# Thinning the semaphore waits in the pipelined attention loop: deeper variance buffers and fewer DVE and PE waits

A Trainium2 kernel in raw Bass, reviewed for correctness before it was run.

## The reference

~~~python
import numpy as np
import jax
import jax.numpy as jnp
def _softmax(x, axis=-1):
    return jax.nn.softmax(x, axis=axis)
def _gelu(x):
    return jax.nn.gelu(x, approximate=True)
def _silu(x):
    return jax.nn.silu(x)
def _sigmoid(x):
    return jax.nn.sigmoid(x)
def _layernorm(x, axis=-1, eps=1e-05):
    m = jnp.mean(x, axis=axis, keepdims=True)
    v = jnp.var(x, axis=axis, keepdims=True)
    return (x - m) / jnp.sqrt(v + eps)
def _scatter_add(tgt, idx, src, axis=0):
    return tgt.at[idx].add(src)
def _segment_sum(src, seg, n):
    return jax.ops.segment_sum(src, seg, n)
kernel_name = 'mk_xattn_ffn_d1_seqx_r2_f5041a'
def setup_inputs(seed: int=0):
    np.random.seed(seed)
    _w = jnp.asarray
    def _rec_inputs():
        import jax
        import jax.numpy as jnp
        _rk = jax.random.key(seed)
        x = 7.22e-05 + 1 * jax.random.normal(jax.random.fold_in(_rk, 1), (64, 512, 512), jnp.float32)
        _lenS = 512 - jax.random.randint(jax.random.fold_in(_rk, 7), (64,), 0, max(1, 512 // 4) + 1, jnp.int32)
        _lenS2 = 77 - jax.random.randint(jax.random.fold_in(_rk, 8), (64,), 0, max(1, 77 // 4) + 1, jnp.int32)
        _ctx_1024P = jax.random.normal(jax.random.fold_in(_rk, 11), (64, 16, 512), jnp.float32)
        _ctx_1024c = jax.random.dirichlet(jax.random.fold_in(_rk, 511), 0.3 * jnp.ones((16,), jnp.float32), (64, 77))
        _ctx_1024t = jnp.einsum('bsk,bkd->bsd', _ctx_1024c, _ctx_1024P)
        _ctx_1024t = _ctx_1024t * jax.lax.rsqrt(jnp.mean(jnp.square(_ctx_1024t)) + 1e-12) * 0.953939
        ctx_1024 = 4.13588e-05 + 0.999923 * (_ctx_1024t + 0.3 * jax.random.normal(jax.random.fold_in(_rk, 611), (64, 77, 512), jnp.float32))
        return (x, ctx_1024)
    x, ctx_1024 = _rec_inputs()
    def _L0_xattn_setup():
        import jax, jax.numpy as jnp
        import numpy as np
        Q_HEADS, KV_HEADS, DIMS = (16, 4, 512)
        HEAD_DIM = DIMS // Q_HEADS
        GROUPS = Q_HEADS // KV_HEADS
        ROPE_BASE = 10000.0
        def rope(x):
            s, d = (x.shape[-2], x.shape[-1])
            inv_freq = 1.0 / ROPE_BASE ** (jnp.arange(0, d, 2, dtype=jnp.float32) / d)
            ang = jnp.arange(s, dtype=jnp.float32)[:, None] * inv_freq[None, :]
            cos, sin = (jnp.cos(ang), jnp.sin(ang))
            x1, x2 = (x[..., 0::2], x[..., 1::2])
            out = jnp.stack([x1 * cos - x2 * sin, x1 * sin + x2 * cos], axis=-1)
            return out.reshape(x.shape).astype(x.dtype)
        key = jax.random.key(seed)
        k1, k2, k3, k4, k5, k6 = jax.random.split(key, 6)
        B, S, E = (4, 1024, 512)
        q = jax.random.normal(k1, (B, S, E), dtype=jnp.float32)
        kv = jax.random.normal(k2, (B, S, E), dtype=jnp.float32)
        sc = 1.0 / np.sqrt(E)
        Wq = jax.random.normal(k3, (E, Q_HEADS, HEAD_DIM), dtype=jnp.float32) * sc
        Wk = jax.random.normal(k4, (E, KV_HEADS, HEAD_DIM), dtype=jnp.float32) * sc
        Wv = jax.random.normal(k5, (E, KV_HEADS, HEAD_DIM), dtype=jnp.float32) * sc
        Wo = jax.random.normal(k6, (HEAD_DIM, E), dtype=jnp.float32) / np.sqrt(HEAD_DIM)
        return {'q': q, 'kv': kv, 'Wq': Wq, 'Wk': Wk, 'Wv': Wv, 'Wo': Wo}
    _L0_xattn_all = _L0_xattn_setup()
    _L0_xattn_in = {k: v for k, v in _L0_xattn_all.items() if k in ('Wq', 'Wk', 'Wv', 'Wo')}
    del _L0_xattn_all
    def _L0_ffn_setup():
        import jax, jax.numpy as jnp
        import numpy as np
        IN_FEATURES = 512
        OUT_FEATURES = 512
        B, S = (8, 2048)
        key = jax.random.key(seed)
        kx, kw = jax.random.split(key)
        x = jax.random.normal(kx, (B, S, IN_FEATURES), dtype=jnp.float32)
        weight = jax.random.normal(kw, (OUT_FEATURES, IN_FEATURES), dtype=jnp.float32) * 0.1
        bias = jnp.zeros((OUT_FEATURES,), dtype=jnp.float32)
        return {'x': x, 'weight': weight, 'bias': bias}
    _L0_ffn_all = _L0_ffn_setup()
    _L0_ffn_in = {k: v for k, v in _L0_ffn_all.items() if k in ('weight', 'bias')}
    del _L0_ffn_all
    return {'x': x, 'ctx_1024': ctx_1024, 'L0_xattn_Wq': _L0_xattn_in['Wq'], 'L0_xattn_Wk': _L0_xattn_in['Wk'], 'L0_xattn_Wv': _L0_xattn_in['Wv'], 'L0_xattn_Wo': _L0_xattn_in['Wo'], 'L0_ffn_weight': _L0_ffn_in['weight'], 'L0_ffn_bias': _L0_ffn_in['bias']}
def reference(x, ctx_1024, L0_xattn_Wq, L0_xattn_Wk, L0_xattn_Wv, L0_xattn_Wo, L0_ffn_weight, L0_ffn_bias):
    import jax
    import jax.numpy as jnp
    def _L0_xattn_ref(q, kv, Wq, Wk, Wv, Wo):
        import jax, jax.numpy as jnp
        import numpy as np
        Q_HEADS, KV_HEADS, DIMS = (16, 4, 512)
        HEAD_DIM = DIMS // Q_HEADS
        GROUPS = Q_HEADS // KV_HEADS
        ROPE_BASE = 10000.0
        def rope(x):
            s, d = (x.shape[-2], x.shape[-1])
            inv_freq = 1.0 / ROPE_BASE ** (jnp.arange(0, d, 2, dtype=jnp.float32) / d)
            ang = jnp.arange(s, dtype=jnp.float32)[:, None] * inv_freq[None, :]
            cos, sin = (jnp.cos(ang), jnp.sin(ang))
            x1, x2 = (x[..., 0::2], x[..., 1::2])
            out = jnp.stack([x1 * cos - x2 * sin, x1 * sin + x2 * cos], axis=-1)
            return out.reshape(x.shape).astype(x.dtype)
        B, S, E = q.shape
        qh = jnp.einsum('bse,ehd->bshd', q, Wq)
        kh = jnp.einsum('bse,ehd->bshd', kv, Wk)
        vh = jnp.einsum('bse,ehd->bshd', kv, Wv)
        qh = qh.reshape(B, S, KV_HEADS, GROUPS, HEAD_DIM).transpose(0, 3, 2, 1, 4)
        kh = kh.transpose(0, 2, 1, 3)
        vh = vh.transpose(0, 2, 1, 3)
        qh = rope(qh)
        kh = rope(kh)
        scores = jnp.einsum('bghsd,bhad->bhsa', qh, kh)
        attn = jax.nn.softmax(scores / HEAD_DIM ** 0.5, axis=-1)
        out = jnp.einsum('bhsa,bhad->bhsd', attn, vh)
        out = out.mean(axis=1)
        return out @ Wo
    def _L0_ffn_ref(x, weight, bias):
        import jax, jax.numpy as jnp
        import numpy as np
        IN_FEATURES = 512
        OUT_FEATURES = 512
        B, S = (8, 2048)
        w_scale = jnp.mean(jnp.abs(weight))
        q_weight = jnp.sign(weight) * (jnp.abs(weight) > 0.5 * w_scale).astype(weight.dtype)
        i_scale = jnp.max(jnp.abs(x)) / 127.0
        q_input = jnp.clip(jnp.round(x / i_scale), -128.0, 127.0)
        out = jnp.einsum('bsk,ok->bso', q_input, q_weight) * w_scale * i_scale
        out = out + bias
        return out
    x = x + _L0_xattn_ref(_layernorm(x, axis=-1), ctx_1024, L0_xattn_Wq, L0_xattn_Wk, L0_xattn_Wv, L0_xattn_Wo)
    x = x + _L0_ffn_ref(_layernorm(x, axis=-1), L0_ffn_weight, L0_ffn_bias)
    return x
_drawn_inputs = setup_inputs
def setup_inputs(seed=0):
    import zlib
    import numpy as np
    out = dict(_drawn_inputs(seed))
    spreads = {'L0_ffn_bias': (0.0, 0.1)}
    factors = {}
    for name, (base, spread) in spreads.items():
        noise = np.random.default_rng([zlib.crc32(name.encode()), seed]).standard_normal(out[name].shape)
        drawn = base * np.exp(spread * noise) if base else spread * noise
        out[name] = jnp.asarray(drawn.astype(out[name].dtype))
    for name, factor in factors.items():
        out[name] = (out[name] * factor).astype(out[name].dtype)
    return out
~~~

## The kernel before

This version passed the check below.

Parts that the change does not touch are left out, as marked.

~~~python
from contextlib import ExitStack
import numpy as np
import concourse.bass as bass
from concourse import mybir
B, S, E = 64, 512, 512
CTX = 77
HEADS, GROUPS, D = 4, 4, 32
HD = HEADS * D
P = 128
EC = E // P
TPB = S // P
NP_ = B * TPB // 2
NT = B * TPB
SC = HEADS * CTX
VC = D + 2
CHUNKS = 3
CR = -(-SC // CHUNKS)
STARTS = [c * CR if (c + 1) * CR <= SC else SC - CR for c in range(CHUNKS)]
CROWS = B * CTX
CT = CROWS // P
CLAST = CROWS - CT * P
XS = 4
UN = 2 * XS
SLOTS = 16
KEPT = SLOTS
RING = SLOTS // XS
ZEROED = 5
BR = 9
CHEAD = 14
CTAIL = (CT - 6) // 4 * 4
GRP = NP_ // UN
PROJ, SCORE, VALUE, HEAD, RESID, STAT, RSTD = range(7)
EPS = 1e-5
MAGIC = float(12582912 + 0x6600)
HALF_OFFSET = 1536.0
ROPE_BASE = 10000.0
# ... lines 37 to 44 left out
def build(nc, x, ctx_in, wq, wk, wv, wo, fw, fb, ident_d, qcos_d, qsin_d, kcos_d, ksin_d, out):
    F32, F32R = mybir.dt.float32, mybir.dt.float32r
    F16, BF16 = mybir.dt.float16, mybir.dt.bfloat16
    ALU, ACT, AX = mybir.AluOpType, mybir.ActivationFunctionType, mybir.AxisListType
    SEGS = segments()
    K_DMAS, V_DMAS = HEADS, len(SEGS)
# ... lines 51 to 54 left out
    with stack:
        def sb(name, shape, dt=F32):
            return stack.enter_context(nc.sbuf_tensor(name, shape, dt))
        def pb(name):
            return stack.enter_context(nc.psum_tensor(name, [P, 512], F32))
        def sem(name):
            return stack.enter_context(nc.semaphore(name))
        k_scr = nc.dram_tensor("k_scr", (P, 2, CROWS), F32, kind="Internal").ap()
        v_scr = nc.dram_tensor("v_scr", (CROWS, HEADS, VC), F32, kind="Internal").ap()
        x_sb = sb("x_sb", [P, XS, TPB, E])
        x1_sb = sb("x1_sb", [P, SLOTS * TPB * E])
        xT_sb = sb("xT_sb", [P, 2, EC, P])
        q_sb = sb("q_sb", [P, 2 * HD])
        qa_sb = sb("qa_sb", [P, 2 * HD])
        qb_sb = sb("qb_sb", [P, 2 * HD])
        qT_sb = sb("qT_sb", [P, 2, 2 * P], F32R)
        e_sb = sb("e_sb", [P, 2, 2, SC])
        pT_sb = sb("pT_sb", [P, 2, CHUNKS * P])
        pv_sb = sb("pv_sb", [P, 2, HEADS, VC])
        pw_sb = sb("pw_sb", [P, 2, HEADS, D + 1])
        pw2_sb = sb("pw2_sb", [P, 2, 2, D + 1])
        o_sb = sb("o_sb", [P, 2, D + 1])
        ost_sb = sb("ost_sb", [P, 2, 2, 2, D], F32R)
        oT_sb = sb("oT_sb", [P, 2, P], F32R)
        sq_sb = sb("sq_sb", [P, E], BF16)
        k_blk = sb("k_blk", [P, 2, 2, SC])
        v_blk = sb("v_blk", [P, 2, CHUNKS, HEADS, VC])
        bn_sb = sb("bn_sb", [P, 2, 6])
        mv_sb = sb("mv_sb", [P, 2, 2])
        ve_sb = sb("ve_sb", [P, 2, 2])
        ve2_sb = sb("ve2_sb", [P, 2])
        negm = sb("negm", [P, UN, 2])
        rs_sb = sb("rs_sb", [P, UN, 2])
        mx_sb = sb("mx_sb", [P, 2, HEADS])
        rinv_sb = sb("rinv_sb", [P, 2, HEADS])
        mhalf = sb("mhalf", [P, 2])
        amax = sb("amax", [P, NT])
        ssq = sb("ssq", [P, NT])
        mean1 = sb("mean1", [P, NT])
        rs2 = sb("rs2", [P, NT])
        cols = sb("cols", [P, 8])
        row_sb = sb("row_sb", [1, P + 2])
        ident = sb("ident", [P, P])
        ident16 = sb("ident16", [P, P], F16)
        ones_sb = sb("ones_sb", [P, P])
        qcos = sb("qcos", [P, TPB, D])
        qsin = sb("qsin", [P, TPB, D])
        wqs = sb("wqs", [P, EC, HD])
        wst = sb("wst", [P, E], F32R)
# ... lines 104 to 110 left out
        def early(*shape):
            n = int(np.prod(shape))
            v = x1_sb[:, at[0]:at[0] + n]
            at[0] += n
# ... lines 115 to 215 left out
        def _(sp):
# ... lines 217 to 227 left out
            def ctx_load(j, n, rows=P):
                sp.wait_ge(cT_done, j + 1)
                sp.dma_start(ctx_sb[0:rows, n, :], ctx_rows[bass.ds((j + 4) * P, rows), :]).then_inc(c_in[n], 16)
            def kv_store(j, n):
                sp.wait_ge(klo_ready, j - 1)
                sp.wait_ge(v_copied, j + 1)
                sp.wait_ge(v_ready, j + 1)
                sp.dma_start(v_scr[bass.ds(j * P, P), :, :], v_sb[:, n % 2, :, :]).then_inc(v_out[n % 2], 16)
                sp.dma_start(k_scr[:, :, bass.ds((j - 2) * P, P)], kT_sb[:, n % 2, :, :])\
                  .then_inc(k_out[n % 2], 16)
# ... lines 238 to 282 left out
            def batch_step(b, k, g, load=True, store=True):
                at_least(sp, added_t, 4 * (b - XS) + 4)
                if load:
                    sp.dma_start(x_sb[:, k, :, :].rearrange("p t e -> p (t e)"),
                                 xv[bass.ds(b, 1)].rearrange("b p t e -> p (b t e)")).then_inc(x_in[k], 16)
                if store:
                    store_x1(b - XS, k, g - 1)
# ... lines 290 to 293 left out
            def kv_step(b, k):
                at_least(sp, sc_done_t, 4 * (b - 2) + 4)
                for h in range(HEADS):
                    sp.dma_start(k_blk[D * h:D * h + D, k % 2, :, CTX * h:CTX * h + CTX],
                                 k_scr[D * h:D * h + D, :, bass.ds(b * CTX, CTX)]).then_inc(k_in[k % 2], 16)
                at_least(sp, pv_done, 2 * (b - 2) + 2)
                for c, r, n, h, a in SEGS:
# ... lines 301 to 314 left out
            def result_out(g, k, b):
                sp.wait_ge(sum_done_t, (g * XS + k) * TPB + TPB)
                sp.dma_start(ov[bass.ds(b, 1)].rearrange("b p t e -> p (b t e)"),
                             x1_sb[:, bass.ds(x1_turn(g, k), TPB * E)]).then_inc(y_out[k], 16)
            def x1_back(g, k):
                sp.wait_ge(y_out[k], (g - RING) * 16 + 16)
                sp.dma_start(x1_sb[:, bass.ds(x1_turn(g, k), TPB * E)],
                             ov[bass.ds(g * XS + k - SLOTS, 1)].rearrange("b p t e -> p (b t e)"))\
                  .then_inc(x1_in[k], 16)
            for k in range(XS):
                sp.wait_ge(x1_out[k], 16 * RING + 16 * ((B - KEPT) // XS))
            LAG = 2
# ... lines 327 to 344 left out
        def _(pool):
# ... lines 346 to 348 left out
            pool.memset(v_blk[:, :, :, :, :], 0.0).then_inc(zeroed, 1)
            pool.memset(mhalf[:, :], -0.5).then_inc(zeroed, 1)
            pool.wait_ge(zeroed, ZEROED)
            def swapped(ap):
                return ap.rearrange("p (a b) -> p a b", b=2)[:, :, ::-1]
            def ctx_step(j, n):
                pool.wait_ge(k_mul, 2 * j + 2)
                at_least(pool, kT_done, j - 1)
                pool.tensor_tensor(kr_sb[:, n, :].rearrange("p (a b) -> p a b", b=2),
                                   ka_sb[:, n, :].rearrange("p (a b) -> p a b", b=2),
                                   swapped(kb_sb[:, n, :]), ALU.add).then_inc(kr_ready, 1)
            ctx_step(0, 0)
            ctx_step(1, 1)
            with pool.Fori(1, (CT + 1) // 2) as g:
                for n in range(2):
                    ctx_step(g * 2 + n, n)
            if (CT + 1) % 2:
                ctx_step(CT, 0)
            pool.wait_ge(qtable_in, 32)
            def step(i, k, g):
                proj, score, value, head, resid, stat, rstd = (stage(i, k, g, lag) for lag in range(RSTD + 1))
                if head:
                    j, kj, gj = head
                    pool.wait_ge(rinv_ready, j + 1)
                    pool.tensor_tensor(pw_sb[:, :, :, :].rearrange("p t h d -> p (t h) d"),
                                       pv_sb[:, :, :, 0:D + 1].rearrange("p t h d -> p (t h) d"),
                                       rinv_sb[:, :, :].rearrange("p t h -> p (t h)").unsqueeze(2)
                                       .broadcast_to([P, 2 * HEADS, D + 1]), ALU.mult).then_inc(o_part, 1)
                if rstd:
                    j, kj, gj = rstd
                    pool.wait_ge(var_ready, j + 1)
                    pool.tensor_tensor(rs2[:, bass.ds(2 * j, 2)], ve2_sb[:, :], mhalf[:, :], ALU.pow)\
                        .then_inc(rs2_ready, 1)
                if head:
                    j, kj, gj = head
                    pool.wait_ge(o_part, 2 * j + 1)
                    pool.tensor_tensor(pw2_sb[:, :, :, :], pw_sb[:, :, 0:2, :], pw_sb[:, :, 2:4, :],
                                       ALU.add).then_inc(o_part, 1)
                if score:
                    j, kj, gj = score
                    pool.wait_ge(stats_ready, 2 * j + 2)
                    pool.tensor_tensor(rs_sb[:, kj, :], ve_sb[:, kj % 2, :], mhalf[:, :], ALU.pow)\
                        .then_inc(rs_ready, 1)
                if head:
                    j, kj, gj = head
                    pool.wait_ge(o_part, 2 * j + 2)
                    pool.tensor_tensor(o_sb[:, :, :], pw2_sb[:, :, 0, :], pw2_sb[:, :, 1, :],
                                       ALU.add).then_inc(o_ready, 1)
                    at_least(pool, oT_done, j)
                    pool.tensor_tensor(ost_sb[:, :, :, 0, :],
                                       pw2_sb[:, :, 0, 0:D].unsqueeze(2).broadcast_to([P, 2, 2, D]),
                                       pw2_sb[:, :, 1, 0:D].unsqueeze(2).broadcast_to([P, 2, 2, D]),
                                       ALU.add).then_inc(o_ready, 1)
                    pool.wait_ge(o_ready, 2 * j + 2)
                    pool.tensor_tensor(ost_sb[:, :, :, 1, :],
                                       o_sb[:, :, 0:D].unsqueeze(2).broadcast_to([P, 2, 2, D]),
                                       ost_sb[:, :, :, 0, :].bitcast(F32), ALU.subtract).then_inc(ost_ready, 1)
                    pool.tensor_tensor(mean1[:, bass.ds(2 * j, 2)], o_sb[:, :, D], negm[:, kj, :],
                                       ALU.subtract).then_inc(mean_ready, 1)
                if proj:
                    j, kj, gj = proj
                    at_least(pool, qT_done, j)
                    pool.wait_ge(q_copied, j + 1)
                    half = slice(2 * (kj % 2), 2 * (kj % 2) + 2)
                    for table, dst in ((qcos, qa_sb), (qsin, qb_sb)):
                        pool.tensor_tensor(dst[:, :].rearrange("p (t h d) -> p t h d", t=2, h=HEADS),
                                           q_sb[:, :].rearrange("p (t h d) -> p t h d", t=2, h=HEADS),
                                           table[:, half, :].unsqueeze(2).broadcast_to([P, 2, HEADS, D]),
                                           ALU.mult).then_inc(rope_mul, 1)
                    pool.wait_ge(rope_mul, 2 * j + 2)
                    pool.tensor_tensor(qa_sb[:, :].rearrange("p (a b) -> p a b", b=2),
                                       qa_sb[:, :].rearrange("p (a b) -> p a b", b=2),
                                       swapped(qb_sb[:, :]), ALU.add).then_inc(qr_ready, 1)
            steps(pool, step)
        @block.scalar
        def _(act):
# ... lines 425 to 464 left out
            def step(i, k, g):
# ... lines 466 to 480 left out
                if score:
                    j, kj, gj = score
                    act.wait_ge(qT_done, j + 1)
                    if resid:
                        act.wait_ge(oT_done, resid[0] + 1)
                    at_least(act, sc_done_t, 2 * j)
                    act.activation(qT_sb[:, 0, :], bank[3][:, 0:2 * P], ACT.Copy).then_inc(qT_copied, 1)
                if resid:
                    j, kj, gj = resid
                    act.wait_ge(oT_done, j + 1)
                    at_least(act, y_done_t, 2 * j)
                    act.activation(oT_sb[:, :, :].rearrange("p t r -> p (t r)"), bank[3][:, 2 * P:4 * P],
                                   ACT.Copy).then_inc(oT_copied, 1)
                if value:
                    j, kj, gj = value
                    act.wait_ge(rs_ready, j + 1)
                    for t in range(2):
                        act.wait_ge(sub_done_t, 2 * j + t + 1)
                        act.activation(e_sb[:, kj % 2, t, :], e_sb[:, kj % 2, t, :], ACT.Exp,
                                       scale=rs_sb[:, kj, t:t + 1]).then_inc(exp_done_t, 1)
                if proj:
                    j, kj, gj = proj
                    act.wait_ge(q_done, j + 1)
                    at_least(act, rope_mul, 2 * j)
                    act.activation(q_sb[:, :], bank[2][:, 0:2 * HD], ACT.Copy).then_inc(q_copied, 1)
                if value:
                    j, kj, gj = value
                    for t in range(2):
# ... lines 509 to 511 left out
                        act.activation(pT_sb[0:CR, t, :], bank[6 + t][0:CR, 0:CHUNKS * P],
                                       ACT.Copy).then_inc(pT_copied_t, 1)
                if stat:
                    j, kj, gj = stat
                    act.wait_ge(added_t, 2 * j + 2)
                    for t in range(2):
                        at_least(act, sq_done, 2 * j + t)
                        act.activation(sq_sb[:, :], x1_at(kj, gj, t), ACT.Square,
                                       accum_out=ssq[:, bass.ds(2 * j + t, 1)]).then_inc(sq_done, 1)
            steps(act, step)
            act.wait_ge(scale_ready, 1)
            act.wait_ge(mean_ready, NP_)
            def quantise(g, k, back):
                j = g * XS + k
# ... lines 526 to 528 left out
                for t in range(2):
                    act.activation(qm_sb[:, 0, t, :], x1_sb[:, bass.ds(x1_turn(g, k) + t * E, E)], ACT.Copy,
                                   bias=MAGIC, scale=stat_of(rs2, j, t, back)).then_inc(quant_01, 1)
            def scale_out(g, k, back):
                j = g * XS + k
# ... lines 534 to 551 left out
        def _(dve):
# ... lines 553 to 560 left out
            dve.wait_ge(ident_in, 16)
            dve.tensor_scalar(wo_t[0:D, 0:D], ident[0:D, 0:D], wo_m[0:D, 0:1], None, ALU.mult).then_inc(wo_ready, 1)
            then(dve.tensor_scalar(woc[:, :], wo4[:, :], 1.0 / HEADS, wo_m[:, 0:1], ALU.mult, ALU.subtract))
            then(dve.tensor_copy(wst[:, :], woc[:, :]))
# ... lines 565 to 569 left out
            def ctx_step(j, n, g, rows=P):
                dve.wait_ge(k_copied, j + 1)
                at_least(dve, kr_ready, j - 1)
                for table, dst in ((kcos, ka_sb), (ksin, kb_sb)):
                    row = table[0:rows, bass.ds(j, 1), :]
                    dve.tensor_tensor(dst[0:rows, n, :].rearrange("p (h d) -> p h d", h=HEADS),
                                      ks_sb[0:rows, n, :].rearrange("p (h d) -> p h d", h=HEADS),
                                      row.broadcast_to([rows, HEADS, D]), ALU.mult).then_inc(k_mul, 1)
                dve.wait_ge(v_copied, j + 1)
                dve.tensor_tensor(vw_sb[0:rows, n, :, :], v_sb[0:rows, n, :, 0:D],
                                  wbar[0:rows, :].unsqueeze(1).broadcast_to([rows, HEADS, D]),
                                  ALU.mult).then_inc(kv_read, 1)
                dve.wait_ge(kv_read, j + 1)
                at_least(dve, v_out[n], 16 * g)
                dve.tensor_reduce(v_sb[0:rows, n, :, D:D + 1].rearrange("p h a -> p (h a)"),
                                  vw_sb[0:rows, n, :, :], AX.X, ALU.add).then_inc(v_ready, 1)
            def low_keys(j, n, rows=P):
                dve.wait_ge(kT_copied, j + 1)
                dve.tensor_tensor(kT_r[:, n, 1, 0:rows], bank[4 + n][:, 0:rows], kT_sb[:, n, 0, 0:rows],
                                  ALU.subtract).then_inc(klo_ready, 1)
            wq_groups = [wq_sb[:, :, :, g, :].rearrange("p c h d -> p (c h) d") for g in range(GROUPS)]
            wq_sum = wqs[:, :, :].rearrange("p c (h d) -> p (c h) d", h=HEADS)
            for j in range(CHEAD):
# ... lines 593 to 595 left out
                if j == 5:
                    dve.wait_ge(wq_in, 16)
                    then(dve.tensor_tensor(wq_sum, wq_groups[0], wq_groups[1], ALU.add))
                elif j == 6:
                    then(dve.tensor_tensor(wq_sum, wq_sum, wq_groups[2], ALU.add))
                elif j == 7:
                    dve.tensor_tensor(wq_sum, wq_sum, wq_groups[3], ALU.add).then_inc(wq_summed, 1)
                elif j == 8:
                    dve.wait_ge(fw_in, 16)
                    dve.tensor_reduce(cols[:, 0:1], fw_sb.rearrange("p c k -> p (c k)"), AX.X, ALU.add,
                                      apply_absolute_value=True).then_inc(fsum_ready, 1)
                elif j == 9:
                    then(dve.tensor_reduce(rcol[:, 0:3], ident[0:BR, 0:BR].rearrange("p (a b) -> p a b", a=3),
                                           AX.X, ALU.add))
                    then(dve.tensor_reduce(rcol[:, 3:6], ident[0:BR, 0:BR].rearrange("p (a b) -> p b a", a=3),
                                           AX.X, ALU.add))
                    dve.wait_ge(fb_in, 16 * BR)
                    then(dve.tensor_copy(bpart16, fbias))
                elif j == 10:
                    then(dve.tensor_scalar(brow[:, :], bpart16, rcol[:, 3:4], None, ALU.mult))
                    then(dve.tensor_tensor(fbias, fbias, bpart16, ALU.subtract))
                elif j == 11:
                    then(dve.tensor_copy(bpart16, fbias))
                    then(dve.scalar_tensor_tensor(out=brow[:, :], in0=bpart16, scalar=rcol[:, 4:5], in1=brow[:, :],
                                                  op0=ALU.mult, op1=ALU.add))
                elif j == 12:
                    then(dve.tensor_tensor(fbias, fbias, bpart16, ALU.subtract))
                    then(dve.scalar_tensor_tensor(out=brow[:, :], in0=fbias, scalar=rcol[:, 5:6], in1=brow[:, :],
                                                  op0=ALU.mult, op1=ALU.add))
            with dve.Fori(CHEAD // 2, CTAIL // 2) as g:
                for n in range(2):
                    ctx_step(g * 2 + n, n, g)
                    low_keys(g * 2 + n - 2, n)
            for j in range(CTAIL, CT + 3):
                if j <= CT:
                    ctx_step(j, j % 2, j // 2, P if j < CT else CLAST)
                low_keys(j - 2, j % 2, P if j - 2 < CT else CLAST)
                o = j - CTAIL
                if o == 0:
                    dve.wait_ge(fsum_done, 2)
                    dve.wait_ge(wq_mean, 1)
                    then(dve.tensor_scalar(wq_m[:, :], bank[6][:, 0:HD], 1.0 / E, None, ALU.mult))
                    dve.tensor_tensor(wqs[:, :, :], wqs[:, :, :], wq_m[:, :].unsqueeze(1).broadcast_to([P, EC, HD]),
                                      ALU.subtract).then_inc(wq_centred, 1)
                    then(dve.tensor_scalar(cols[:, 1:2], bank[6][:, HD:HD + 1], 1.0 / (E * E), None, ALU.mult))
                    then(dve.tensor_scalar(cols[:, 2:3], cols[:, 1:2], 0.5, None, ALU.mult))
                    then(dve.tensor_scalar(cols[:, 3:4], cols[:, 1:2], -0.5, None, ALU.mult))
                    then(dve.tensor_copy(ident16[:, :], ident[:, :]))
                if o < EC:
                    then(dve.tensor_scalar(fpos[:, o, :], fw_sb[:, o, :], cols[:, 2:3], None, ALU.is_gt))
                    then(dve.tensor_scalar(fneg[:, o, :], fw_sb[:, o, :], cols[:, 3:4], None, ALU.is_lt))
                    dve.tensor_tensor(w16[:, o, :], fpos[:, o, :], fneg[:, o, :], ALU.subtract).then_inc(f_tern, 1)
            def step(i, k, g):
                proj, score, value, head, resid, stat, rstd = (stage(i, k, g, lag) for lag in range(RSTD + 1))
                if rstd:
                    j, kj, gj = rstd
                    at_least(dve, rs2_ready, j)
                    dve.wait_ge(sq_done, 2 * j + 2)
                    dve.tensor_scalar(ve2_sb[:, :], ssq[:, bass.ds(2 * j, 2)], 1.0 / E, EPS, ALU.mult, ALU.add)\
                       .then_inc(var_ready, 1)
                if proj:
                    j, kj, gj = proj
                    dve.wait_ge(x_in[kj // 2], gj * 16 + 16)
                    dve.bn_stats(bn_sb[:, 0, :], x_sb[:, kj // 2, 2 * (kj % 2), :]).then_inc(bn_step, 1)
                if head:
                    j, kj, gj = head
                    dve.wait_ge(pv_copied, j + 1)
                    dve.reciprocal(rinv_sb[:, :, :], pv_sb[:, :, :, D + 1]).then_inc(rinv_ready, 1)
                if proj:
                    j, kj, gj = proj
                    dve.bn_stats(bn_sb[:, 1, :], x_sb[:, kj // 2, 2 * (kj % 2) + 1, :]).then_inc(bn_step, 1)
                    dve.wait_ge(bn_step, 2 * j + 2)
                if stat:
                    j, kj, gj = stat
                    dve.wait_ge(added_t, 2 * j + 2)
                    dve.tensor_reduce(amax[:, bass.ds(2 * j, 2)],
                                      x1_at(kj, gj).rearrange("p (t e) -> p t e", t=2), AX.X, ALU.max,
                                      apply_absolute_value=True).then_inc(amax_done, 1)
                if proj:
                    j, kj, gj = proj
                    for t in range(2):
                        dve.bn_aggr(mv_sb[:, t, :], bn_sb[:, t, :]).then_inc(mv_ready, 1)
                    at_least(dve, rs_ready, j - 1)
                    dve.wait_ge(mv_ready, 2 * j + 2)
                    dve.tensor_scalar(ve_sb[:, kj % 2, :], mv_sb[:, :, 1], float(D), D * EPS, ALU.mult, ALU.add)\
                       .then_inc(stats_ready, 1)
                    dve.tensor_scalar(negm[:, kj, :], mv_sb[:, :, 0], -1.0, None, ALU.mult)\
                       .then_inc(stats_ready, 1)
                if score:
                    j, kj, gj = score
                    dve.wait_ge(qT_copied, j + 1)
                    if resid:
                        dve.wait_ge(oT_copied, resid[0] + 1)
                    dve.tensor_tensor(qT_sb[:, 1, :], bank[3][:, 0:2 * P], qT_sb[:, 0, :].bitcast(F32),
                                      ALU.subtract).then_inc(qlo_ready, 1)
                if resid:
                    j, kj, gj = resid
                    if kj % 2 == 0:
                        dve.wait_ge(x1_out[kj // 2], gj * 16 + 16)
                    for t in range(2):
                        dve.wait_ge(y_done_t, 2 * j + t + 1)
                        dve.scalar_tensor_tensor(out=x1_at(kj, gj, t), in0=x_sb[:, kj // 2, 2 * (kj % 2) + t, :],
                                                 scalar=negm[:, kj, t:t + 1], in1=bank[t][:, :],
                                                 op0=ALU.add, op1=ALU.add).then_inc(added_t, 1)
                if score:
                    j, kj, gj = score
                    at_least(dve, pT_done_t, 2 * (j - 2) + 2)
                    for t in range(2):
                        dve.wait_ge(sc_done_t, 2 * j + t + 1)
                        dve.tensor_reduce(mx_sb[:, t, :], bank[4 + t][:, 0:SC].rearrange("p (h a) -> p h a", h=HEADS),
                                          AX.X, ALU.max).then_inc(mx_ready, 1)
                    for t in range(2):
                        dve.wait_ge(mx_ready, 2 * j + t + 1)
                        dve.tensor_tensor(e_sb[:, kj % 2, t, :].rearrange("p (h a) -> p h a", h=HEADS),
                                          bank[4 + t][:, 0:SC].rearrange("p (h a) -> p h a", h=HEADS),
                                          mx_sb[:, t, :].unsqueeze(2).broadcast_to([P, HEADS, CTX]),
                                          ALU.subtract).then_inc(sub_done_t, 1)
            steps(dve, step)
            done[0] = 0
            def mids(ins):
                done[0] += 1
                ins.then_inc(mid, 1)
                dve.wait_ge(mid, done[0])
            dve.wait_ge(amax_done, NP_)
            dve.wait_ge(rs2_ready, NP_)
            mids(dve.tensor_tensor(st_a, amax[:, :], rs2[:, :], ALU.mult))
            dve.tensor_reduce(cols[:, 2:3], st_a, AX.X, ALU.max).then_inc(scale_T, 1)
            dve.wait_ge(scale_row, 1)
            dve.tensor_reduce(row_sb[0:1, 0:1], bank[0][0:1, 0:P], AX.X, ALU.max).then_inc(scale_B, 1)
            dve.wait_ge(scale_row, 2)
            mids(dve.tensor_scalar(cols[:, 4:5], bank[1][:, 0:1], 1.0 / 127.0, None, ALU.mult))
            dve.tensor_tensor(cols[:, 6:7], cols[:, 1:2], cols[:, 4:5], ALU.mult).then_inc(mid, 1)
            done[0] += 1
            mids(dve.reciprocal(cols[:, 5:6], cols[:, 4:5]))
            dve.tensor_scalar(cols[:, 6:7], cols[:, 6:7], 1e-30, None, ALU.max).then_inc(mid, 1)
            done[0] += 1
            dve.tensor_scalar(rs2[:, :], rs2[:, :], cols[:, 5:6], None, ALU.mult).then_inc(scale_ready, 1)
            dve.wait_ge(mid, done[0])
            a, a1, a2, part, row = (cols[0:BR, 3:4], rcol[:, 6:7], rcol[:, 7:8], a16[:, :], rcol[:, 3:4])
            mids(dve.reciprocal(a, cols[0:BR, 6:7]))
            mids(dve.tensor_copy(part, a))
            mids(dve.tensor_tensor(a1, a, part, ALU.subtract))
            mids(dve.tensor_scalar(row, part, rcol[:, 0:1], None, ALU.mult))
            mids(dve.tensor_copy(part, a1))
            mids(dve.tensor_tensor(a2, a1, part, ALU.subtract))
            mids(dve.scalar_tensor_tensor(out=row, in0=part, scalar=rcol[:, 1:2], in1=row,
                                          op0=ALU.mult, op1=ALU.add))
            mids(dve.scalar_tensor_tensor(out=row, in0=a2, scalar=rcol[:, 2:3], in1=row,
                                          op0=ALU.mult, op1=ALU.add))
            dve.tensor_scalar(bones[:, :], ones_sb[0:BR, :], row, None, ALU.mult).then_inc(bias_ready, 1)
            def unoffset(j, m):
                dve.wait_ge(qT2_done, 2 * j + m + 1)
                at_least(dve, ffn_done_t, 4 * j + 2 * m - 2)
                dve.tensor_scalar(q16T_sb[:, 2 * m:2 * m + 2, :, :],
                                  bank[m][:, :].bitcast(F16).rearrange("p (t c r) -> p t c r", t=2, c=EC),
                                  -HALF_OFFSET, None, ALU.add).then_inc(qT2_copied, 1)
            def add(g, k, t):
                dve.wait_ge(scaled_t, (g * XS + k) * TPB + t + 1)
                x1_tile = x1_sb[:, bass.ds(x1_turn(g, k) + t * E, E)]
                dve.tensor_tensor(x1_tile, x1_tile, u_sb[:, t, :], ALU.add).then_inc(sum_done_t, 1)
            def quantise(g, k, back):
                j = g * XS + k
# ... lines 758 to 760 left out
                for t in range(2):
                    dve.tensor_scalar(qm_sb[:, 1, t, :], x1_sb[:, bass.ds(x1_turn(g, k) + (2 + t) * E, E)],
                                      stat_of(rs2, j, 2 + t, back), MAGIC, ALU.mult, ALU.add).then_inc(quant_23, 1)
            def turn(g, k, back):
                j = g * XS + k
                left = B - j if isinstance(j, int) else B
                for m in range(2):
                    if left > 1:
# ... lines 769 to 785 left out
        def _(pe):
# ... lines 787 to 832 left out
            for j in range(CTAIL, CT + 3):
                if j + 1 <= CT:
                    ctx_T(j + 1, (j + 1) % 4, (j + 1) // 4, P if j + 1 < CT else CLAST)
                if j <= CT:
                    ctx_kv(j, j % 4, P if j < CT else CLAST)
                if j - 2 < CT:
                    ctx_kT(j - 2, j % 4)
# ... lines 840 to 850 left out
            def step(i, k, g):
                proj, score, value, head, resid, stat, rstd = (stage(i, k, g, lag) for lag in range(RSTD + 1))
                if proj:
                    j, kj, gj = proj
                    if kj % 2 == 0:
                        pe.wait_ge(x_in[kj // 2], gj * 16 + 16)
                    for t in range(2):
                        at_least(pe, added_t, 2 * (j - 5) + t + 1)
                        if isinstance(j, int) and j < 5:
                            at_least(pe, xT_copied_t, 2 * (j - 1) + t + 1)
                        for c in range(EC):
                            last = pe.transpose(bank[t][:, c * P:(c + 1) * P],
                                                x_sb[:, kj // 2, 2 * (kj % 2) + t, c * P:(c + 1) * P], ident[:, :])
                        last.then_inc(xT_done_t, 1)
                    if isinstance(j, int) and j == 0:
                        ctx_kT(CT, CT % 4, CLAST)
                if score:
                    j, kj, gj = score
                    at_least(pe, qlo_ready, j)
                    if isinstance(i, int):
                        at_least(pe, oT_copied, i - RESID)
                    else:
                        pe.wait_ge(oT_copied, resid[0])
                    pe.wait_ge(qr_ready, j + 1)
                    for t in range(2):
                        last = pe.transpose(bank[3][:, t * P:(t + 1) * P], qa_sb[:, t * HD:(t + 1) * HD],
                                            ident[:, :])
                    last.then_inc(qT_done, 1)
                if resid:
                    j, kj, gj = resid
                    pe.wait_ge(ost_ready, j + 1)
                    if not score:
                        pe.wait_ge(oT_copied, j)
                        pe.wait_ge(qT_copied, NP_)
                    for t in range(2):
                        last = pe.transpose(bank[3][:, (2 + t) * P:(3 + t) * P],
                                            ost_sb[:, t, :, :, :].rearrange("p a b d -> p (a b d)").bitcast(F32),
                                            ident[:, :])
                    last.then_inc(oT_done, 1)
                if proj:
                    j, kj, gj = proj
                    at_least(pe, q_copied, j)
                    for t in range(2):
                        pe.wait_ge(xT_copied_t, 2 * j + t + 1)
                        for c in range(EC):
                            last = pe.matmul(bank[2][:, t * HD:(t + 1) * HD], xT_sb[:, t, c, :], wqs[:, c, :],
                                             start=c == 0, stop=c == EC - 1)
                    last.then_inc(q_done, 1)
                if resid:
                    j, kj, gj = resid
                    pe.wait_ge(oT_copied, j + 1)
                    if not proj:
                        pe.wait_ge(xT_copied_t, NT)
                        pe.wait_ge(added_t, 2 * j)
                    for t in range(2):
                        pe.matmul(bank[t][:, :], oT_sb[:, t, :], wst[:, :], start=True, stop=True)\
                          .then_inc(y_done_t, 1)
                if value:
                    j, kj, gj = value
                    at_least(pe, pv_copied, j)
                    at_least(pe, pT_copied_t, 2 * j)
                    for t in range(2):
                        pe.wait_ge(exp_done_t, 2 * j + t + 1)
                        for c, start in enumerate(STARTS):
                            last = pe.transpose(bank[6 + t][0:CR, c * P:(c + 1) * P],
                                                e_sb[:, kj % 2, t, start:start + CR], ident[:, :])
                        last.then_inc(pT_done_t, 1)
                if score:
                    j, kj, gj = score
                    slot = kj // 2 % 2
                    if kj % 2 == 0:
                        pe.wait_ge(k_in[slot], gj * (2 * K_DMAS * 16) + (kj // 4 + 1) * (K_DMAS * 16))
                    at_least(pe, sub_done_t, 2 * j)
                    pe.wait_ge(qlo_ready, j + 1)
                    for t in range(2):
                        for n, (a, b) in enumerate(((0, 1), (1, 0), (0, 0))):
                            last = pe.matmul(bank[4 + t][:, 0:SC], qT_sb[:, a, t * P:(t + 1) * P],
                                             k_blk[:, slot, b, :].bitcast(F32R), start=n == 0, stop=n == 2)
                        last.then_inc(sc_done_t, 1)
                if value:
                    j, kj, gj = value
# ... lines 932 to 934 left out
                    for t in range(2):
                        pe.wait_ge(pT_copied_t, 2 * j + t + 1)
                        for c in range(CHUNKS):
                            last = pe.matmul(bank[6][:, t * HEADS * VC:(t + 1) * HEADS * VC],
# ... lines 939 to 948 left out
            def q_T(j, m):
                pe.wait_ge(quant_23 if m else quant_01, 2 * j + 2)
                at_least(pe, qT2_copied, 2 * j + m - 1)
                for t in range(2):
# ... lines 953 to 978 left out
def kernel(**inputs):
# ... lines 980 to 1006 left out
    aps = [nc.dram_tensor(n, a.shape, mybir.dt.from_np(a.dtype), kind="ExternalInput").ap()
           for n, a in arrays.items()]
    out = nc.dram_tensor("out_y", (B, S, E), mybir.dt.float32, kind="ExternalOutput").ap()
# ... lines 1010 to 1013 left out
~~~

## The change

The change takes wait instructions out of the seven-stage pair pipeline wherever another wait already gives the order. `ve_sb` grows to four slots and `ve2_sb` to two, so that the vector engine need not wait for the Pool's power operations before it writes the next variances. On the tensor engine, waits on banks 2, 3, 6 and 7 that earlier waits imply are dropped; there and on the vector engine, some per-tile waits become one wait per pair. The low-half query subtraction moves ahead of the variance scaling, so that scores can start sooner.

~~~diff
--- before.py
+++ after.py
@@ -80,10 +80,10 @@
         k_blk = sb("k_blk", [P, 2, 2, SC])
         v_blk = sb("v_blk", [P, 2, CHUNKS, HEADS, VC])
         bn_sb = sb("bn_sb", [P, 2, 6])
         mv_sb = sb("mv_sb", [P, 2, 2])
-        ve_sb = sb("ve_sb", [P, 2, 2])
-        ve2_sb = sb("ve2_sb", [P, 2])
+        ve_sb = sb("ve_sb", [P, 4, 2])
+        ve2_sb = sb("ve2_sb", [P, 2, 2])
         negm = sb("negm", [P, UN, 2])
         rs_sb = sb("rs_sb", [P, UN, 2])
         mx_sb = sb("mx_sb", [P, 2, HEADS])
         rinv_sb = sb("rinv_sb", [P, 2, HEADS])
@@ -376,9 +376,9 @@
                                        .broadcast_to([P, 2 * HEADS, D + 1]), ALU.mult).then_inc(o_part, 1)
                 if rstd:
                     j, kj, gj = rstd
                     pool.wait_ge(var_ready, j + 1)
-                    pool.tensor_tensor(rs2[:, bass.ds(2 * j, 2)], ve2_sb[:, :], mhalf[:, :], ALU.pow)\
+                    pool.tensor_tensor(rs2[:, bass.ds(2 * j, 2)], ve2_sb[:, kj % 2, :], mhalf[:, :], ALU.pow)\
                         .then_inc(rs2_ready, 1)
                 if head:
                     j, kj, gj = head
                     pool.wait_ge(o_part, 2 * j + 1)
@@ -386,9 +386,9 @@
                                        ALU.add).then_inc(o_part, 1)
                 if score:
                     j, kj, gj = score
                     pool.wait_ge(stats_ready, 2 * j + 2)
-                    pool.tensor_tensor(rs_sb[:, kj, :], ve_sb[:, kj % 2, :], mhalf[:, :], ALU.pow)\
+                    pool.tensor_tensor(rs_sb[:, kj, :], ve_sb[:, kj % 4, :], mhalf[:, :], ALU.pow)\
                         .then_inc(rs_ready, 1)
                 if head:
                     j, kj, gj = head
                     pool.wait_ge(o_part, 2 * j + 2)
@@ -648,11 +648,10 @@
             def step(i, k, g):
                 proj, score, value, head, resid, stat, rstd = (stage(i, k, g, lag) for lag in range(RSTD + 1))
                 if rstd:
                     j, kj, gj = rstd
-                    at_least(dve, rs2_ready, j)
                     dve.wait_ge(sq_done, 2 * j + 2)
-                    dve.tensor_scalar(ve2_sb[:, :], ssq[:, bass.ds(2 * j, 2)], 1.0 / E, EPS, ALU.mult, ALU.add)\
+                    dve.tensor_scalar(ve2_sb[:, kj % 2, :], ssq[:, bass.ds(2 * j, 2)], 1.0 / E, EPS, ALU.mult, ALU.add)\
                        .then_inc(var_ready, 1)
                 if proj:
                     j, kj, gj = proj
                     dve.wait_ge(x_in[kj // 2], gj * 16 + 16)
@@ -674,35 +673,37 @@
                 if proj:
                     j, kj, gj = proj
                     for t in range(2):
                         dve.bn_aggr(mv_sb[:, t, :], bn_sb[:, t, :]).then_inc(mv_ready, 1)
-                    at_least(dve, rs_ready, j - 1)
+                if score:
+                    j, kj, gj = score
+                    if resid:
+                        dve.wait_ge(oT_copied, resid[0] + 1)
+                    else:
+                        dve.wait_ge(qT_copied, j + 1)
+                    dve.tensor_tensor(qT_sb[:, 1, :], bank[3][:, 0:2 * P], qT_sb[:, 0, :].bitcast(F32),
+                                      ALU.subtract).then_inc(qlo_ready, 1)
+                if proj:
+                    j, kj, gj = proj
                     dve.wait_ge(mv_ready, 2 * j + 2)
-                    dve.tensor_scalar(ve_sb[:, kj % 2, :], mv_sb[:, :, 1], float(D), D * EPS, ALU.mult, ALU.add)\
+                    dve.tensor_scalar(ve_sb[:, kj % 4, :], mv_sb[:, :, 1], float(D), D * EPS, ALU.mult, ALU.add)\
                        .then_inc(stats_ready, 1)
                     dve.tensor_scalar(negm[:, kj, :], mv_sb[:, :, 0], -1.0, None, ALU.mult)\
                        .then_inc(stats_ready, 1)
-                if score:
-                    j, kj, gj = score
-                    dve.wait_ge(qT_copied, j + 1)
-                    if resid:
-                        dve.wait_ge(oT_copied, resid[0] + 1)
-                    dve.tensor_tensor(qT_sb[:, 1, :], bank[3][:, 0:2 * P], qT_sb[:, 0, :].bitcast(F32),
-                                      ALU.subtract).then_inc(qlo_ready, 1)
                 if resid:
                     j, kj, gj = resid
                     if kj % 2 == 0:
                         dve.wait_ge(x1_out[kj // 2], gj * 16 + 16)
-                    for t in range(2):
-                        dve.wait_ge(y_done_t, 2 * j + t + 1)
+                    dve.wait_ge(y_done_t, 2 * j + 2)
+                    for t in range(2):
                         dve.scalar_tensor_tensor(out=x1_at(kj, gj, t), in0=x_sb[:, kj // 2, 2 * (kj % 2) + t, :],
                                                  scalar=negm[:, kj, t:t + 1], in1=bank[t][:, :],
                                                  op0=ALU.add, op1=ALU.add).then_inc(added_t, 1)
                 if score:
                     j, kj, gj = score
                     at_least(dve, pT_done_t, 2 * (j - 2) + 2)
-                    for t in range(2):
-                        dve.wait_ge(sc_done_t, 2 * j + t + 1)
+                    dve.wait_ge(sc_done_t, 2 * j + 2)
+                    for t in range(2):
                         dve.tensor_reduce(mx_sb[:, t, :], bank[4 + t][:, 0:SC].rearrange("p (h a) -> p h a", h=HEADS),
                                           AX.X, ALU.max).then_inc(mx_ready, 1)
                     for t in range(2):
                         dve.wait_ge(mx_ready, 2 * j + t + 1)
@@ -865,32 +866,23 @@
                     if isinstance(j, int) and j == 0:
                         ctx_kT(CT, CT % 4, CLAST)
                 if score:
                     j, kj, gj = score
-                    at_least(pe, qlo_ready, j)
-                    if isinstance(i, int):
-                        at_least(pe, oT_copied, i - RESID)
-                    else:
-                        pe.wait_ge(oT_copied, resid[0])
                     pe.wait_ge(qr_ready, j + 1)
                     for t in range(2):
                         last = pe.transpose(bank[3][:, t * P:(t + 1) * P], qa_sb[:, t * HD:(t + 1) * HD],
                                             ident[:, :])
                     last.then_inc(qT_done, 1)
                 if resid:
                     j, kj, gj = resid
                     pe.wait_ge(ost_ready, j + 1)
-                    if not score:
-                        pe.wait_ge(oT_copied, j)
-                        pe.wait_ge(qT_copied, NP_)
                     for t in range(2):
                         last = pe.transpose(bank[3][:, (2 + t) * P:(3 + t) * P],
                                             ost_sb[:, t, :, :, :].rearrange("p a b d -> p (a b d)").bitcast(F32),
                                             ident[:, :])
                     last.then_inc(oT_done, 1)
                 if proj:
                     j, kj, gj = proj
-                    at_least(pe, q_copied, j)
                     for t in range(2):
                         pe.wait_ge(xT_copied_t, 2 * j + t + 1)
                         for c in range(EC):
                             last = pe.matmul(bank[2][:, t * HD:(t + 1) * HD], xT_sb[:, t, c, :], wqs[:, c, :],
@@ -907,11 +899,10 @@
                           .then_inc(y_done_t, 1)
                 if value:
                     j, kj, gj = value
                     at_least(pe, pv_copied, j)
-                    at_least(pe, pT_copied_t, 2 * j)
-                    for t in range(2):
-                        pe.wait_ge(exp_done_t, 2 * j + t + 1)
+                    pe.wait_ge(exp_done_t, 2 * j + 2)
+                    for t in range(2):
                         for c, start in enumerate(STARTS):
                             last = pe.transpose(bank[6 + t][0:CR, c * P:(c + 1) * P],
                                                 e_sb[:, kj % 2, t, start:start + CR], ident[:, :])
                         last.then_inc(pT_done_t, 1)
~~~

## The check

The check is the build for the chip, then a run in the instruction-level simulator with its race detector on. The run must end, and the outputs must be finite and agree with the reference within bounds. The ways it can end:

A. it passes
B. a data race: two accesses to the same memory (SBUF, PSUM or DRAM) that nothing orders, a PSUM bank conflict among them
C. a semaphore race: a wait that different increments can meet, or an increment or clear that is not ordered with a wait and can change what the wait sees
D. deadlock or hang: instructions wait on each other for ever, whether the build finds the cycle, the simulator stops, or the run times out
E. NaN or inf turns up in an output or on the way
F. wrong values: finite, but they differ from the reference by more than the check allows
G. a read of memory that was never written or still holds another tile's data, or an access out of bounds
H. the build refuses the kernel: no space, an operand or instruction that the hardware rules do not allow, or a check of the builder such as low-precision accumulation
I. the chip stops the program with an error

## The review, before the run

Stage lags are PROJ 0 to RSTD 6, with NP_ = 128 pairs. At step i an engine handles pair i-lag, and the drain runs to step 133. Each removed wait needs another path in fill, steady state and drain.

**Bank 3 (PE writes; ACT and DVE read).** The waits on `qlo_ready`, `oT_copied` and `qT_copied` before the transposes are gone.
- In step i-1, PE already ran `pe.wait_ge(oT_copied, j + 1)` before the output matmul and `pe.wait_ge(qlo_ready, j + 1)` before the score matmul. Both readers have finished before step i writes.
- At step 129, the first without a score stage, the waits of step 128 cover pair 127's subtraction and pair 124's copy. Safe.

**DVE `qlo`.** With `resid` it waits only on `oT_copied`. ACT issues the `qT_sb[:, 0, :]` copy earlier in the same step, so in-order completion covers the read. The wait also keeps the two readers of bank 3 apart.

**Bank 2.** `at_least(pe, q_copied, j)` is gone. PE has just passed `qr_ready` for pair i-1, and the Pool reached that add only after `pool.wait_ge(q_copied, j + 1)`. Safe from step 1 on.

**Banks 6 and 7.** The removed `pT_copied_t` 2j was already waited for by the previous step's value matmuls. `pv_copied` stays.

**Merged waits.** `y_done_t`, `sc_done_t` and `exp_done_t` at 2j+2 count both increments. Neither producer needs the consumer between its two tiles, so no cycle appears.

**DVE reorder.** `qlo` at step i needs the Pool's step i-1, which needs `stats_ready` from step i-2. No deadlock.

**`ve_sb`, four slots.** Pair j+4 overwrites pair j at DVE step j+4. Earlier in that step DVE waits for `pv_copied` of pair j+1. That follows an exp which waited for `rs_ready` j+2, so the Pool's read of pair j is done. Every reuse happens while PROJ and HEAD are both live. Safe.

**`ve2_sb`, two slots: least trusted.** DVE writes `ve2_sb[:, kj % 2, :]` after only `dve.wait_ge(sq_done, 2 * j + 2)`; `at_least(dve, rs2_ready, j)` is gone. The Pool reads the slot in the `ALU.pow` into `rs2`. Pair j+2 reuses the slot of pair j.

In steady state the order is indirect. The Pool's pow for j at step j+6 precedes its `ost_ready` increment for head j+3 in that same step. That leads through `oT_done`, `oT_copied`, `y_done_t`, `added_t` and `sq_done` to DVE step j+8. The proof needs a head stage in the Pool's step j+6.

In the drain that head stage disappears:
- The Pool's step 130 has head 127 and rstd 124, and gives the last `ost_ready` (128).
- The Pool's step 131 has only rstd 125. It reads slot 1 (kj = 5) and increments only `rs2_ready`.
- DVE's step 133 has rstd 127 and writes slot 1 (kj = 7) after `sq_done` reaches 256.
- `sq_done` 256 comes from ACT's stat 127, hence from `added_t` 256, `y_done_t` 256, `oT_copied` 128 and `ost_ready` 128. That last one is Pool step 130, before the pow for pair 125.

No remaining wait on DVE, ACT or PE inside the steps observes a Pool increment after step 130. `dve.wait_ge(rs2_ready, NP_)` comes only after the last write. The Pool's read for pair 125 and the DVE's write for pair 127 are therefore unordered. Pair 126 against 124 is still ordered, through step 130.

In practice the small pow probably finishes long before the DVE's reduction and additions, so values likely survive. A detector that follows semaphore order should still report it.

**Numerics, shapes, space.** The arithmetic is unchanged and the slices remain [P, 2]. The buffers grow by 24 bytes per partition; SBUF is fairly full, but that should fit.

Chances: A 20%, B 73%, C 1%, D 2%, E 0.5%, F 1%, G 0.5%, H 1.5%, I 0.5%.

Forecast: B

## The result

The version failed with a data race.

~~~text
RaceCondition: Single-core race (core 0)
WRITE(ve2_sb) without proper synchronization with prior op READ(ve2_sb) which is Pool instruction #1455, but this WRITE is only synchronized with Pool instructions through #1453.
Prior Instruction I-1670 :  PL TensorTensor wait:S[var_ready]>=126 out=[dt.float32@rs2_set+250:[[256, 128], [1, 2]]] in=[dt.float32@ve2_sb_set+2:[[4, 128], [1, 2]], dt.float32@mhalf_set:[[2, 128], [1, 2]]] op=AluOpType.pow  update:S[rs2_ready]++1
Current Instruction I-4407 : DVE TensorScalarPtr wait:S[sq_done]>=256 out=[dt.float32@ve2_sb_set+2:[[4, 128], [1, 2]]] in=[dt.float32@ssq_set+254:[[256, 128], [1, 2]], 0.001953125, 0.00001] op0=AluOpType.mult reverse0=False op1=AluOpType.add reverse1=False apply_transpose=False is_tensor_scalar_addr=False is_scalar_tensor_tensor=False is_tensor_tensor_scan=False negate_second_output=False  update:S[var_ready]++1
~~~

## The repair

A later version passed the same check. Against the failing version:

~~~diff
--- before.py
+++ after.py
@@ -643,18 +643,20 @@
                     then(dve.tensor_copy(ident16[:, :], ident[:, :]))
                 if o < EC:
                     then(dve.tensor_scalar(fpos[:, o, :], fw_sb[:, o, :], cols[:, 2:3], None, ALU.is_gt))
                     then(dve.tensor_scalar(fneg[:, o, :], fw_sb[:, o, :], cols[:, 3:4], None, ALU.is_lt))
                     dve.tensor_tensor(w16[:, o, :], fpos[:, o, :], fneg[:, o, :], ALU.subtract).then_inc(f_tern, 1)
             def step(i, k, g):
                 proj, score, value, head, resid, stat, rstd = (stage(i, k, g, lag) for lag in range(RSTD + 1))
                 if rstd:
                     j, kj, gj = rstd
+                    if not resid:
+                        dve.wait_ge(rs2_ready, j - 1)
                     dve.wait_ge(sq_done, 2 * j + 2)
                     dve.tensor_scalar(ve2_sb[:, kj % 2, :], ssq[:, bass.ds(2 * j, 2)], 1.0 / E, EPS, ALU.mult, ALU.add)\
                        .then_inc(var_ready, 1)
                 if proj:
                     j, kj, gj = proj
                     dve.wait_ge(x_in[kj // 2], gj * 16 + 16)
                     dve.bn_stats(bn_sb[:, 0, :], x_sb[:, kj // 2, 2 * (kj % 2), :]).then_inc(bn_step, 1)
                 if head:
                     j, kj, gj = head
~~~

## Why

The fault is in the DVE's `rstd` block. The change gave `ve2_sb` two slots, wrote `ve2_sb[:, kj % 2, :]`, and removed `at_least(dve, rs2_ready, j)` altogether. With two slots the writer of pair j still needs the Pool's read of pair j-2 to be over, which is `rs2_ready` at j-1. No direct wait for that remains.

The message gives the pairs by its offsets. The Pool's `pow` writes `rs2_set+250`, so 2j = 250 and j = 125; it reads `ve2_sb_set+2`, slot 1. The DVE instruction reads `ssq_set+254`, so j = 127, and it writes the same slot. These waits agree: `var_ready` >= 126 and `sq_done` >= 256.

For most pairs the order still exists, by an indirect path:
- The Pool runs `rstd` of pair j in step j+6. Later in that step it runs `head` of pair j+3, which ends in `ost_ready`.
- PE waits for that `ost_ready` in its `resid` block of step j+7, and the resulting `y_done_t` is waited for by the DVE in its own step j+7.
- The DVE's reuse of the slot, in step j+8, comes after that wait in program order.

The path needs `head` of pair j+3 to exist, so j can be at most 124. For j = 125 pair 128 does not exist.

The last steps run as follows:
1. Pool step 130 has `head` 127 and `rstd` 124. After its last `ost_ready` come the `mean1` subtraction and then, in step 131, the `pow` of pair 125.
2. DVE step 131 has `resid` 127 and waits `y_done_t` 256. This shows the last `ost_ready` and nothing later on the Pool.
3. DVE step 133 waits only `sq_done` 256. That leads back through `added_t` 256 and `y_done_t` 256 to the same `ost_ready`. It then overwrites slot 1.

This agrees with the tool's numbers. If `pow` 125 is Pool instruction #1455, and waits carried on an instruction are not counted apart, `mean1` is #1454 and the subtraction that increments `ost_ready` is #1453. The write is "only synchronized with Pool instructions through #1453".

The repair is one wait: `if not resid: dve.wait_ge(rs2_ready, j - 1)`. `rstd` is live without `resid` only in steps 132 and 133, for pairs 126 and 127. For pair 127 it waits for 126, and the 126th increment of `rs2_ready` is carried by the `pow` of pair 125. So the read itself is ordered before the write: this cures the fault and does not only silence the check. For pair 126 it waits for 125, the `pow` of pair 124, which step 130 already ordered; that half is redundant.

The wait cannot close a cycle. The `pow` of pair 125 needs `var_ready` 126, which the DVE gave in step 131.

The other edits have nothing to do with it: the four slots of `ve_sb`, the moved query subtraction, the merged waits, and the waits removed on PE. The repair leaves them all in place and the later version passed the same check. The run that failed does not show whether another pair of accesses would have been reported after this one; the run that passed reported none.

## On a chip

Nothing on a chip orders the two accesses either, and the Trainium skill's architecture page calls unsynchronised access by independent engines a real hazard; a late Pool read would give pair 125 a wrong, finite `rs2`. By the code the window is narrow: between the two writes of slot 1 lie, among other work, two 512-wide additions on the DVE and two Square passes on ScalarE, and the Pool's read covers two elements per partition. No run on a chip is shown, so whether it would ever strike is open.

## The review in hindsight

The review named letter, buffer, slot and pairs correctly. The deciding step was to follow the indirect order into the drain: "The Pool's step 131 has only rstd 125. It reads slot 1 (kj = 5) and increments only `rs2_ready`", set against `sq_done` 256 leading back no further than Pool step 130.

One link of its steady-state proof is off by a pair. It says the `ost_ready` of head j+3 "leads through `oT_done`, `oT_copied`, `y_done_t`, `added_t` and `sq_done` to DVE step j+8". Followed pair by pair, that chain ends in the `sq_done` of pair j+3, which the DVE's `rstd` block waits for in step j+9. The `sq_done` waited for in step j+8 belongs to pair j+2, and through its own `added_t` it goes back to head j+2 in Pool step j+5, before the `pow` of pair j. The reuse is still ordered, among other ways by the DVE's own wait on `y_done_t` for pair j+3, in its `resid` block one step earlier, and by ScalarE's wait on `oT_done` for pair j+3, which stands in ScalarE's step j+7 before the Square passes of pair j+2. Writing the pair index beside each semaphore would have shown this. The conclusion stands, because these two ways go through a `resid` block of step j+7, which is missing for exactly the reuse in question, and the Pool's step 131 increments only `rs2_ready`, which no remaining wait inside the steps observes.

## What to carry to other kernels

When a direct wait is removed because a longer path implies it, write out that path with the pair index at each semaphore, and list the stages it passes through. Then check the last steps of the pipeline, where those stages switch off one by one while the buffer is still being reused. More slots relax the count to wait for, here from j to j-1, but do not remove the need for an order. Here a wait confined to the drain restored the missing order; elsewhere that has to be checked against the path that covers the other steps.
